# A change to a kernel

A Trainium2 kernel in raw Bass. Each change is traced through the code before it is run; then its result is given, and at the end why.

## The inputs

From the reference program:

~~~python
kernel_name = 'mk_flamingo_gated_d1_seqx_r4_573a83'
~~~

The reference program's inputs, by name, type and shape:

~~~text
x: float32 [16, 128, 256]
ctx_1024: float32 [16, 128, 256]
g_xattn: float32 [1]
g_ffn: float32 [1]
L0_xattn_Wq: float32 [256, 256]
L0_xattn_bq: float32 [256]
L0_xattn_Wk: float32 [256, 256]
L0_xattn_bk: float32 [256]
L0_xattn_Wv: float32 [256, 256]
L0_xattn_bv: float32 [256]
L0_xattn_Wo: float32 [256, 256]
L0_xattn_bo: float32 [256]
L0_ffn_Wg: float32 [256, 16]
L0_ffn_W1: float32 [16, 256, 512]
L0_ffn_b1: float32 [16, 512]
L0_ffn_W11: float32 [16, 256, 512]
L0_ffn_b11: float32 [16, 512]
L0_ffn_W2: float32 [16, 512, 256]
L0_ffn_b2: float32 [16, 256]
L0_ffn_Ws1: float32 [256, 1024]
L0_ffn_bs1: float32 [1024]
L0_ffn_Ws11: float32 [256, 1024]
L0_ffn_bs11: float32 [1024]
L0_ffn_Ws2: float32 [1024, 256]
L0_ffn_bs2: float32 [256]
~~~

## The kernel

This version passes the check below. Parts that the changes do not touch are left out, as marked.

~~~python
from contextlib import ExitStack
import concourse.bass as bass
from concourse import mybir
P = 128
F32 = mybir.dt.float32
F32R = mybir.dt.float32r
I32 = mybir.dt.int32
U32 = mybir.dt.uint32
ALU = mybir.AluOpType
ACT = mybir.ActivationFunctionType
AX = mybir.AxisListType
TILES = 16
D = 256
DC = D // P
CTX = 128
NH = 16
DH = D // NH
# ... lines 18 to 21 left out
E = 16
HID = 512
HC = HID // P
SHID = 1024
SC = SHID // P
HALVES = SHID // HID
EPS = 1e-5
SCALE = DH ** -0.5
PAIRS = TILES // 2
UNITS = 4
TOKENS = TILES * P
TOPK = 2
BLOCKS = (TOPK * TOKENS + E * (P - 1)) // P
ROWS = BLOCKS * P
XBUFS = 4
AHEAD = 6
LOOPED = (BLOCKS - 1 - AHEAD) // 4 * 4
# ... lines 39 to 44 stand in the diff
ZROWS = WSLOTS * DCOLS // D
ZDMAS = -(-BLOCKS // ZROWS)
GROUP = 4
PIECES = UNITS * (PAIRS - 4)
GATHERS = 8
NEXT_PIECES = 4
PAD = TILES // 2
EARLY = 2 * (PAIRS - 2)
C_ID, C_TRI, C_ONE, C_HM = 0, P, 2 * P, 3 * P
C_IE = C_HM + HG
C_IB = C_IE + E
C_IT = C_IB + BLOCKS
# ... lines 57 to 59 left out
def flamingo_layer(nc, x, ctx_t, attn_w, col_bias, bo, g_xattn, g_ffn, w_gate, up_w, down_w, expert_bias,
                   bs2, consts, out):
    es = ExitStack()
    with es:
        def sb(name, shape, dt=F32):
            return es.enter_context(nc.sbuf_tensor(name, shape, dt))
        def sem(name):
            return es.enter_context(nc.semaphore(name))
        sorted_x = nc.dram_tensor("sorted_x", (ROWS, D), F32, kind="Internal").ap()
        sorted_y = nc.dram_tensor("sorted_y", (ROWS, D), F32, kind="Internal").ap()
        big = es.enter_context(nc.psum_tensor("big", [P, 2, 2, 512], F32))
        mid = es.enter_context(nc.psum_tensor("mid", [P, 2, 512], F32))
        work = es.enter_context(nc.psum_tensor("work", [P, 512], F32))
        last = es.enter_context(nc.psum_tensor("last", [P, 512], F32))
        zbank = (last, work)
        const = sb("const", [P, CONSTS])
        ident = const[:, C_ID:C_ID + P]
        bias = sb("bias", [P, BIASES])
        tanh_g = sb("tanh_g", [P, 2])
        gates_in = sb("gates_in", [P, 2])
        x_all = sb("x_all", [P, TILES, D])
        xf_all = sb("xf_all", [P, TILES, D])
        xfT_hi = sb("xfT_hi", [P, DC, TOKENS], F32R)
        xfT_lo = sb("xfT_lo", [P, DC, TOKENS], F32R)
        bs2_bc = sb("bs2_bc", [P, D])
        u_hi = sb("u_hi", [P, USLOTS, UCOLS], F32R)
        u_lo = sb("u_lo", [P, USLOTS, UCOLS], F32R)
        dring = sb("dring", [P, WSLOTS, DCOLS])
# ... lines 88 to 93 stand in the diff
        idxf = sb("idxf", [P, TOPK, 2])
# ... lines 95 to 102 stand in the diff
        gate = sb("gate", [P, TOPK, TILES])
        gtmp = sb("gtmp", [P, 3, TILES])
# ... lines 105 to 111 stand in the diff
            taken[0] += cols
            assert taken[0] <= ARENA, taken[0]
            return arena[:, taken[0] - cols:taken[0]]
        kblk = part(2 * RH * CTX).rearrange("p (s h k) -> p s h k", s=2, h=RH)
        probs = part(2 * HG * CTX).rearrange("p (s h k) -> p s h k", s=2, h=HG)
        pT = part(2 * 4 * P).rearrange("p (g h q) -> p g h q", g=2, h=4)
        wqkvo = part(4 * DC * D).rearrange("p (w c n) -> p w c n", w=4, c=DC)
        vpad = part(2 * UNITS * HG * CW).rearrange("p (s u h c) -> p s u h c", s=2, u=UNITS, h=HG)
        xn = part(2 * D).rearrange("p (b n) -> p b n", b=2)
        xnT = part(DC * 2 * P).rearrange("p (c n) -> p c n", c=DC)
        ctxT = part(DC * 2 * CTX).rearrange("p (c n) -> p c n", c=DC)
# ... lines 123 to 143 stand in the diff
        d_hi, d_lo = u_hi[:, 0, 2 * 512:UCOLS], u_lo[:, 0, 2 * 512:UCOLS]
# ... lines 145 to 153 stand in the diff
        mv2 = sb("mv2", [P, 2, 2])
        ve1 = sb("ve1", [P, 2])
        ve2 = sb("ve2", [P, 2])
        rs1 = sb("rs1", [P, 2])
        rs2 = sb("rs2", [P, 2])
# ... lines 159 to 169 stand in the diff
        xfT_ps = sem("xfT_ps")
        xfT_ready = sem("xfT_ready")
        xnT_ps = sem("xnT_ps")
        xnT_ready = sem("xnT_ready")
        xsT_ready = sem("xsT_ready")
        const_loaded = sem("const_loaded")
        bias_loaded = sem("bias_loaded")
        x_head_loaded = sem("x_head_loaded")
        x_next_loaded = sem("x_next_loaded")
        x_loaded = sem("x_loaded")
# ... lines 180 to 196 left out
        xfT_hi_kept = sem("xfT_hi_kept")
        rows_hi = sem("rows_hi")
# ... lines 199 to 242 left out
        w_even = sem("w_even")
        w_odd = sem("w_odd")
        xs0_loaded = sem("xs0_loaded")
        xs1_loaded = sem("xs1_loaded")
        xs2_loaded = sem("xs2_loaded")
        xs3_loaded = sem("xs3_loaded")
        xs_loaded = (xs0_loaded, xs1_loaded, xs2_loaded, xs3_loaded)
        xs_ps = sem("xs_ps")
        up_ps = sem("up_ps")
# ... lines 252 to 254 left out
        g_ready = sem("g_ready")
        gt_ps = sem("gt_ps")
        down_ps = sem("down_ps")
        y_ready = sem("y_ready")
# ... lines 259 to 275 left out
        def chunk_used(engine, n):
# ... lines 277 to 279 left out
            else:
                engine.wait_ge(gs_used, (HC - 1) * h + c + 1)
        block = es.enter_context(nc.Block())
        LAST = PAIRS - 1
        @block.sync
        def _(sp):
            sp.dma_start(x_all[:, 0:2, :], x[:, 0:2, :]).then_inc(x_head_loaded, 16)
            sp.dma_start(const[:, :], consts).then_inc(const_loaded, 16)
            sp.dma_start(ctxT, ctx_t[0]).then_inc(ctx_loaded, 16)
            sp.dma_start(wqkvo[:, 0:2], attn_w[:, 0:2]).then_inc(qk_w_loaded, 16)
            sp.dma_start(bias[:, :], col_bias).then_inc(bias_loaded, 16)
            sp.dma_start(x_all[:, 2:4, :], x[:, 2:4, :]).then_inc(x_next_loaded, 16)
            sp.dma_start(wqkvo[:, 2:4], attn_w[:, 2:4]).then_inc(vo_w_loaded, 16)
            sp.dma_start(x_all[:, 4:TILES, :], x[:, 4:TILES, :]).then_inc(x_loaded, 16)
            sp.dma_start(bo_bc, bo.partition_broadcast(P)).then_inc(bo_loaded, 16)
            sp.dma_start(gates_in[:, 0:1], g_xattn.partition_broadcast(P)).then_inc(gate_in_loaded, 16)
            sp.dma_start(gates_in[:, 1:2], g_ffn.partition_broadcast(P)).then_inc(gate_in_loaded, 16)
            sp.wait_ge(wg_zero, 1)
            sp.dma_start(wg_pad[:, :, 0:E], w_gate).then_inc(wg_loaded, 16)
            def load_raw(i):
                sp.dma_start(raw[:, i % 2, :], up_w[i]).then_inc(raw_odd if i % 2 else raw_even, 16)
            def load_down(i):
                done = w_odd if i % 2 else w_even
                sp.dma_start(dring[:, i % WSLOTS, :], down_w[i]).then_inc(done, 16)
                if 0 < i <= E:
                    sp.dma_start(bring[:, i % WSLOTS, :], expert_bias[i - 1].partition_broadcast(P)).then_inc(done, 16)
            sp.wait_ge(exps_done, 1)
            sp.wait_ge(xs_zero, 1)
            for r in range(0, BLOCKS, ZROWS):
                n = min(ZROWS, BLOCKS - r)
                sp.dma_start(sorted_x[r * P:(r + n) * P, :].rearrange("(p t) n -> p t n", p=P),
                             dring[:, :, :].rearrange("p s (t n) -> p (s t) n", n=D)[:, 0:n, :]).then_inc(zeroed, 16)
            sp.wait_ge(ctx_loaded, 48)
            sp.wait_ge(zeroed, 16 * ZDMAS)
            sp.dma_start(raw_first, up_w[0]).then_inc(raw_first_loaded, 16)
            load_down(0)
            sp.dma_start(bs2_bc[:, :], bs2.partition_broadcast(P)).then_inc(w_even, 16)
            def keep_xf(j):
                for b in range(2):
                    sp.wait_ge(xf_ready, 2 * j + b + 1)
                    sp.dma_start(xf_all[:, 2 * j + b, :], xfs[:, b, :]).then_inc(xf_kept, 16)
            with sp.Fori(0, LAST - 1) as j:
                keep_xf(j)
            sp.wait_ge(split_done, 1)
            sp.dma_start(raw_first, up_w[1]).then_inc(raw_odd, 16)
            keep_xf(LAST - 1)
            sp.wait_ge(o_taken, TILES)
            load_raw(2)
            keep_xf(LAST)
            sp.wait_ge(split_done, 2)
            load_down(1)
            sp.wait_ge(w_even, 32)
            load_down(2)
            sp.wait_ge(scattered, 16 * TILES * TOPK)
            for b in range(XBUFS):
                sp.dma_start(xs[:, b, :], sorted_x[b * P:(b + 1) * P, :]).then_inc(xs_loaded[b], 16)
            sp.wait_ge(table_ready, 1)
            for i in range(3, ITEMS):
                sp.wait_ge(split_done, i - 1)
                load_raw(i)
                sp.wait_ge(w_odd if i % 2 else w_even, 32 * (i // 2))
                if i == 3:
                    sp.wait_ge(z_ps, TILES)
                else:
                    end = sp.value_load(blk_end[0:1, bass.ds(i - WSLOTS - 1, 1)], min_val=1, max_val=BLOCKS)
                    sp.wait_ge(y_ready, end)
                load_down(i)
        @block.tensor
        def _(pe):
            mm, tr = nc.tensor.matmul, nc.tensor.transpose
            def project_xnT(j, bank=work):
                pe.wait_ge(xn_ready, 2 * j + 2)
                for b in range(2):
                    for c in range(DC):
                        i = tr(bank[:, (2 * c + b) * P:(2 * c + b + 1) * P], xn[:, b, c * P:(c + 1) * P], ident)
                i.then_inc(xnT_ps, 1)
            def project(w, src, done, bank):
                for m in range(DC):
                    for c in range(DC):
                        i = mm(bank[:, m * 2 * P:(m + 1) * 2 * P], wqkvo[:, w, c, m * P:(m + 1) * P], src[:, c, :],
                               start=(c == 0), stop=(c == DC - 1))
                i.then_inc(done, 1)
            def project_k(j):
                pe.wait_ge(ctx_loaded, 16 * j + 16)
                project(1, ctxT, k_ps, work)
            def project_q(j, bank=work):
                pe.wait_ge(xnT_ready, j + 1)
                project(0, xnT, q_ps, bank)
            def project_v(j, bank=work):
                for b in range(2):
                    for c in range(DC):
                        i = mm(bank[:, b * D:(b + 1) * D], ctxT[:, c, b * CTX:(b + 1) * CTX], wqkvo[:, 2, c, :],
                               start=(c == 0), stop=(c == DC - 1))
                i.then_inc(v_ps, 1)
            def scores(j, u):
# ... lines 375 to 379 left out
                if not (isinstance(n, int) and n < 2):
                    pe.wait_ge(exps_done, n - 1)
                for r in range(RT):
                    strip = slice(r * P // RT, (r + 1) * P // RT)
                    i = mm(big[:, u % 2, r, :], qT[strip, m, b * P:(b + 1) * P],
# ... lines 385 to 425 left out
            def pair(j, slot, ahead, ahead2, behind):
                for u in range(UNITS):
                    if behind and u == 0:
                        pe.wait_ge(lg_taken, j - 1) if not isinstance(j, int) or j > 1 else pe.wait_ge(xnT_ready, j + 2)
# ... lines 430 to 434 left out
                    if behind and u == 1:
                        pe.wait_ge(kT_ready, DC * j + 2 * DC) if ahead else pe.wait_ge(o_taken, 2 * j - 1)
# ... lines 437 to 440 left out
                    if ahead2 and u == 3:
                        pe.wait_ge(xfT_ready, j) if behind else pe.wait_ge(v_copied, j + 2)
                        project_xnT(j + 2)
                    transpose_probs(j, u)
                    if ahead and u == 0:
                        pe.wait_ge(o_taken, 2 * j - 1) if behind else pe.wait_ge(xnT_ready, j + 2)
                        project_k(j + 1)
                    if ahead and u == 1:
                        pe.wait_ge(o_taken, 2 * j) if behind else pe.wait_ge(kT_ready, DC * j + 2 * DC)
                        project_q(j + 1)
                    if behind and u == 2:
                        pe.wait_ge(v_copied, j + 2) if ahead else pe.wait_ge(o_taken, 2 * j)
# ... lines 453 to 498 left out
            def shared_down(s, tiles=range(GROUP)):
                slot = (ITEMS - 1) % WSLOTS if s >= TILES // GROUP else 0
                for t in tiles:
# ... lines 502 to 504 left out
                    for c in range(HC):
                        if t == 0:
                            pe.wait_ge(gsh_ready, HC * s + c + 1)
# ... lines 508 to 514 left out
            pe.wait_ge(xfT_kept, 2)
# ... lines 516 to 523 left out
            mm(mid[:, 1, 0:E], const[:, C_ONE:C_ONE + P], run[:, 0, PAD + TILES - 1, :], start=True, stop=True).then_inc(totals_ps, 1)
            mm(mid[:, 0, 0:TILES * E], const[:, C_TRI:C_TRI + P], oh[:, PAD:, :].rearrange("p t e -> p (t e)"), start=True, stop=False)
            mm(mid[:, 0, 0:TILES * E], const[:, C_ONE:C_ONE + P], run[:, 0, PAD - 1:PAD + TILES - 1, :].rearrange("p t e -> p (t e)"),
               start=False, stop=True).then_inc(rank_ps, 1)
            shared_up(0, 3)
            pe.wait_ge(xfT_kept, 4)
# ... lines 530 to 533 left out
            pe.wait_ge(w_even, 32)
            shared_down(0)
            pe.wait_ge(xfT_kept, PAIRS)
# ... lines 537 to 540 left out
            def item_of(b):
                return pe.value_load(blk_item[0:1, bass.ds(b, 1)], min_val=1, max_val=E)
            def transpose_rows(b, q):
                pe.wait_ge(xs_loaded[q], 4 * (b - q) + 16)
                if not (isinstance(b, int) and b < 1):
                    pe.wait_ge(xsT_ready, b)
                for c in range(DC):
                    i = tr(work[:, c * P:(c + 1) * P], xs[:, q, c * P:(c + 1) * P], ident)
                i.then_inc(xs_ps, 1)
            def up(b, p):
                item = item_of(b)
                slot = pe.snap(item % USLOTS)
                pe.wait_ge(split_done, pe.snap(item + 1))
                pe.wait_ge(w_even, pe.snap(32 * (item // 2) + 32))
                pe.wait_ge(w_odd, pe.snap(32 * ((item + 1) // 2)))
                pe.wait_ge(xsT_ready, b + 1)
                if not (isinstance(b, int) and b < 2):
                    pe.wait_ge(h_taken, b - 1)
                for w in range(2):
                    for k in range(DC):
                        o = (w * DC + k) * HID
                        x_hi, x_lo = xsT_hi[:, p, k * P:(k + 1) * P], xsT_lo[:, p, k * P:(k + 1) * P]
                        mm(big[:, p, w, :], x_hi, u_hi[:, slot, o:o + HID], start=(k == 0), stop=False)
                        mm(big[:, p, w, :], x_hi, u_lo[:, slot, o:o + HID], start=False, stop=False)
                        i = mm(big[:, p, w, :], x_lo, u_hi[:, slot, o:o + HID], start=False, stop=(k == DC - 1))
                i.then_inc(up_ps, 1)
            def transpose_hidden(b, p):
                pe.wait_ge(g_ready, b + 1)
# ... lines 569 to 583 stand in the diff
            pe.wait_ge(z_taken, 3 * GROUP)
            def slot(n, q, rows, ahead):
                p = q % 2
                if ahead:
                    up(n + 1, 1 - p)
                if rows:
                    transpose_rows(n + 3, (q + 3) % XBUFS)
                transpose_hidden(n, p)
                down(n - 1, 1 - p)
            transpose_rows(0, 0)
# ... lines 594 to 603 left out
            for n in range(1, 5):
                slot(n, n % XBUFS, True, True)
            with pe.Fori(1, LOOPED // 4) as i:
                for q in range(1, 5):
                    slot(4 * i + q, q % XBUFS, True, True)
            for n in range(LOOPED + 1, BLOCKS - 1):
                slot(n, n % XBUFS, n + 3 < BLOCKS, True)
            pe.wait_ge(h_taken, BLOCKS)
            pe.wait_ge(split_done, ITEMS)
            shared_up(4, 0)
            transpose_hidden(BLOCKS - 1, (BLOCKS - 1) % 2)
            down(BLOCKS - 2, BLOCKS % 2)
            shared_up(4, 1)
            down(BLOCKS - 1, (BLOCKS - 1) % 2)
            def last_down(n):
                h, c = divmod(n, HC)
                pe.wait_ge(gs_lo_ready, n + 1)
                if n == 0:
                    pe.wait_ge(d_split, 1)
                    pe.wait_ge(g_ready, BLOCKS)
                    pe.wait_ge(xsT_ready, BLOCKS)
                    pe.wait_ge(gT_ready, BLOCKS)
                    pe.wait_ge(y_ready, BLOCKS)
                for t in range(GROUP):
# ... lines 628 to 630 left out
                    w_hi, w_lo = d_hi[:, c * D:(c + 1) * D], d_lo[:, c * D:(c + 1) * D]
                    mm(last_bank[t][:, 0:D], g_hi, w_hi, start=(c == 0), stop=False)
# ... lines 633 to 644 left out
        def _(act):
# ... lines 646 to 664 left out
            def copy_heads(j, u):
                n = 4 * j + u
                act.wait_ge(av_ready, n + 1)
                nc.scalar.activation(outT[:, u, :], last[:, 0:P], ACT.Identity, bias=bias[:, B_V + u % 2:B_V + u % 2 + 1]) \
# ... lines 669 to 672 left out
            def pair(j, ahead, ahead2):
                for u in range(UNITS):
# ... lines 675 to 677 left out
                    elif ahead:
# ... lines 679 to 687 left out
            with act.Fori(1, LAST - 1) as j:
# ... lines 689 to 692 left out
            for n in range(NEXT_PIECES):
                part = slice(n * UCOLS // NEXT_PIECES, (n + 1) * UCOLS // NEXT_PIECES)
                nc.scalar.activation(u_hi[:, 1, part], raw_first[:, part], ACT.Copy).then_inc(next_hi, 1)
            def shared_silu(s, c):
                n = HC * s + c
                o = B_S1 + HC * (s // (TILES // GROUP)) + c
# ... lines 699 to 701 left out
                nc.scalar.activation(sil[:, c % 2, :], big[:, c % 2, 0, :], ACT.Silu, bias=bias[:, o:o + 1]) \
                    .then_inc(silu_ready, 1)
            for s in range(4):
                for c in range(HC):
                    shared_silu(s, c)
            act.wait_ge(gate_exp_in, 1)
            nc.scalar.activation(gtmp[:, 1, :], gtmp[:, 0, :], ACT.Exp).then_inc(gate_exp, 1)
            def silu(b, p):
                act.wait_ge(h1_ready, b + 1)
                if isinstance(b, int) and b < 1:
                    act.wait_ge(z_taken, 4 * GROUP - 1)
                else:
                    act.wait_ge(g_ready, b)
                nc.scalar.activation(last[:, :], hb1[:, p, :], ACT.Silu).then_inc(s_ready, 1)
            def copy_hidden(b, p):
# ... lines 717 to 732 stand in the diff
                if store:
# ... lines 734 to 743 stand in the diff
            with act.Fori(1, LOOPED // 4) as i:
# ... lines 745 to 751 stand in the diff
                if n >= 2:
                    chunk_used(act, n - 2)
                nc.scalar.activation(gs_hi[:, n % 2, :], gshT[:, h % 2, c, :], ACT.Copy).then_inc(gs_hi_ready, 1)
            for n in range(4 * HC):
                shared_silu(4 + n // HC, n % HC)
                if n < 2:
                    store_rows(BLOCKS - 2 + n, (BLOCKS + n) % 2)
                round_hidden(n)
            for t in range(TILES):
                act.wait_ge(combined, t + 1)
# ... lines 762 to 765 left out
        def _(dve):
# ... lines 767 to 775 left out
            def norm_var(src, mv, ve, b, done):
                carry()
                link(v.bn_stats(stats[:, b, :], src))
                carry()
                link(v.bn_aggr(mv[:, b, :], stats[:, b, :]))
                v.tensor_scalar(ve[:, b:b + 1], mv[:, b, 1:2], EPS, None, ALU.add).then_inc(done, 1)
            def ln1_stats(j, b):
                norm_var(x_all[:, 2 * j + b, :], mv1, ve1, b, ln1_var)
            def ln1_apply(j, b):
                dve.wait_ge(ln1_rstd, 2 * j + b + 1)
                if not (isinstance(j, int) and j < 1):
                    dve.wait_ge(xnT_ps, j)
                v.tensor_scalar(xn[:, b, :], x_all[:, 2 * j + b, :], mv1[:, b, 0:1], rs1[:, b:b + 1],
                                ALU.subtract, ALU.mult).then_inc(xn_ready, 1)
            def add_attention(j, b, bank=work):
# ... lines 791 to 793 left out
                v.scalar_tensor_tensor(out=x_all[:, n, :], in0=bank[:, 0:D], scalar=tanh_g[:, 0:1], in1=x_all[:, n, :],
                                       op0=ALU.mult, op1=ALU.add).then_inc(o_taken, 1)
# ... lines 796 to 799 left out
            def ln2_apply(j, b):
# ... lines 801 to 804 left out
                v.tensor_scalar(xfs[:, b, :], x_all[:, n, :], mv2[:, b, 0:1], rs2[:, b:b + 1],
                                ALU.subtract, ALU.mult).then_inc(xf_ready, 1)
# ... lines 807 to 829 left out
            def copy_q(j, bank=work):
# ... lines 831 to 833 left out
                for m in range(DC):
                    v.tensor_scalar(qT[:, m, :], bank[:, m * 2 * P:(m + 1) * 2 * P], bias[:, B_Q + m:B_Q + m + 1], SCALE,
                                    ALU.add, ALU.mult).then_inc(qT_ready, 1)
# ... lines 837 to 842 left out
            def copy_xfT(j):
                dve.wait_ge(xfT_ps, j + 1)
                if not (isinstance(j, int) and j < 1):
                    dve.wait_ge(lg_ps, j)
                    dve.wait_ge(xfT_kept, j)
                v.tensor_copy(xfT[:, :, :].rearrange("p c n -> p (c n)"), work[:, :]).then_inc(xfT_ready, 1)
# ... lines 849 to 869 left out
            def count_early():
                link(marks(0, EARLY))
                src, cur, step = oh, 1, 1
                while step < EARLY:
                    link(v.tensor_tensor(run[:, cur, PAD:PAD + EARLY, :], src[:, PAD:PAD + EARLY, :],
                                         src[:, PAD - step:PAD + EARLY - step, :], ALU.add))
                    src, cur, step = run[:, cur], 1 - cur, 2 * step
# ... lines 877 to 884 left out
            def pair(j, slot, ahead, behind, ahead2):
                for u in range(UNITS):
# ... lines 887 to 910 left out
                    if ahead and u == 2:
# ... lines 912 to 914 left out
                    if behind and u == 2:
# ... lines 916 to 918 left out
                    if behind and u == 3:
                        choose_copy(j - 1)
                        choose(j - 1)
            v.memset(oh[:, 0:PAD, :], 0.0)
            v.memset(run[:, :, 0:PAD, :], 0.0)
            v.memset(pre[:, :, :], 0.0)
            v.memset(mhalf[:, :], -0.5).then_inc(half_ready, 1)
# ... lines 926 to 932 left out
            copy_xnT(0, mid[:, 0, :])
# ... lines 934 to 938 left out
            copy_q(0, last)
            dve.wait_ge(vpad_zero, 1)
            copy_v(0, 0, mid[:, 1, :])
# ... lines 942 to 949 left out
            pair(0, 0, True, False, True)
            pair(1, 1, True, True, True)
            before = links[0]
            LINKS = 2 * (2 * 2 + 2 * 2 + 4)
            with dve.Fori(1, LAST // 2) as i:
                base[0] = (i - 1) * LINKS
                for q in range(2):
                    pair(2 * i + q, q, True, True, True)
            assert links[0] - before == LINKS, links[0] - before
            base[0] = (LAST // 2 - 2) * LINKS
# ... lines 960 to 969 stand in the diff
                for c in chunks:
                    n = HC * s + c
                    o = B_S11 + HC * (s // (TILES // GROUP)) + c
                    dve.wait_ge(silu_ready, n + 1)
                    if 2 <= s < 6:
                        dve.wait_ge(z_ps, GROUP * (s - 1))
                    v.scalar_tensor_tensor(out=gshT[:, s % 2, c, :], in0=big[:, c % 2, 1, :], scalar=bias[:, o:o + 1],
                                           in1=sil[:, c % 2, :], op0=ALU.add, op1=ALU.mult).then_inc(gsh_ready, 1)
            def add_shared(s, tiles=range(GROUP)):
                h, g = divmod(s, TILES // GROUP)
                for t in tiles:
# ... lines 981 to 986 left out
                    v.scalar_tensor_tensor(out=x_all[:, tile, :], in0=bank[:, 0:D], scalar=tanh_g[:, 1:2],
                                           in1=x_all[:, tile, :], op0=ALU.mult, op1=ALU.add).then_inc(z_taken, 1)
                    dve.wait_ge(z_taken, n + 1)
            for b in range(2):
                add_attention(LAST, b, last if b else work)
# ... lines 992 to 1001 left out
            v.tensor_tensor(gtmp[:, 0, :], top2[:, 1, :], top2[:, 0, :], ALU.subtract).then_inc(gate_exp_in, 1)
            shared_hidden(0, [2])
            def r3(i):
                return rt[:, i, :].rearrange("p (t e) -> p t e", t=TILES)
            ROUND = float(1 << 23)
            AT = E // 2
            dve.wait_ge(totals_ps, 1)
            link(v.tensor_scalar(cnt[:, 0, :], mid[:, 1, 0:E], P / 2 - 0.5, 1.0 / P, ALU.add, ALU.mult))
            link(v.tensor_scalar(cnt[:, 1, :], cnt[:, 0, :], ROUND, None, ALU.add))
            link(v.tensor_scalar(pre[:, 0, AT:], cnt[:, 1, :], -ROUND, 1.0, ALU.add, ALU.max))
            cur, step = 0, 1
            while step < E:
                link(v.tensor_tensor(pre[:, 1 - cur, AT:], pre[:, cur, AT:], pre[:, cur, AT - step:AT + E - step], ALU.add))
                cur, step = 1 - cur, 2 * step
            ends, starts = pre[:, cur, AT:], pre[:, cur, AT - 1:AT + E - 1]
            dve.wait_ge(rank_ps, 1)
            ins = v.scalar_tensor_tensor(out=r3(0), in0=starts.unsqueeze(1).to_broadcast([P, TILES, E]), scalar=float(P),
                                         in1=mid[:, 0, 0:TILES * E].rearrange("p (t e) -> p t e", t=TILES), op0=ALU.mult, op1=ALU.add)
# ... lines 1020 to 1022 left out
            prod = rt[:, 1:1 + TOPK, :].rearrange("p k (t e) -> p k t e", t=TILES)
            link(v.tensor_tensor(prod, chosen[:, :, :, :], r3(0).unsqueeze(1).to_broadcast([P, TOPK, TILES, E]), ALU.mult))
            link(v.tensor_reduce(pos_f[:, :, :].rearrange("p k t -> p (k t)"), prod.rearrange("p k t e -> p (k t) e"), AX.X, ALU.add))
            v.tensor_copy(pos[:, :, :], pos_f[:, :, :]).then_inc(pos_ready, 1)
            shared_hidden(1, [0])
            v.tensor_copy(blk_end[:, :], ends)
            link(v.tensor_tensor(blk_cmp[:, :, :], ends.unsqueeze(1).to_broadcast([P, BLOCKS, E]),
                                 const[:, C_IB:C_IB + BLOCKS].unsqueeze(2).to_broadcast([P, BLOCKS, E]), ALU.is_le))
            link(v.tensor_reduce(blk_f[:, :], blk_cmp[:, :, :], AX.X, ALU.add))
            v.tensor_scalar(blk_item[:, :], blk_f[:, :], float(E - 1), 1.0, ALU.min, ALU.add).then_inc(table_ready, 1)
            def next_lo(n):
                part = slice(n * UCOLS // NEXT_PIECES, (n + 1) * UCOLS // NEXT_PIECES)
                dve.wait_ge(next_hi, n + 1)
                return v.tensor_tensor(u_lo[:, 1, part], raw_first[:, part], u_hi[:, 1, part], ALU.subtract)
# ... lines 1037 to 1041 left out
            dve.wait_ge(w_even, 32)
            add_shared(0)
            shared_hidden(2, range(HC))
            add_shared(1)
            shared_hidden(3, range(HC))
# ... lines 1047 to 1050 left out
            dve.wait_ge(gate_exp, 1)
            link(v.tensor_scalar(gtmp[:, 2, :], gtmp[:, 1, :], 1.0, None, ALU.add))
            link(v.reciprocal(gtmp[:, 0, :], gtmp[:, 2, :]))
            link(v.tensor_scalar(gate[:, 0, :], gtmp[:, 0, :], tanh_g[:, 1:2], None, ALU.mult))
            v.tensor_tensor(gate[:, 1, :], gate[:, 0, :], gtmp[:, 1, :], ALU.mult).then_inc(gates_ready, 1)
            def slot_of(b):
                item = dve.value_load(blk_item[0:1, bass.ds(b, 1)], min_val=1, max_val=E)
                return dve.snap(item % WSLOTS)
            def add_biases(b, p):
                slot = slot_of(b)
                dve.wait_ge(up_ps, b + 1)
# ... lines 1062 to 1081 stand in the diff
                if ahead:
                    add_biases(n + 1, 1 - p)
                if rows:
                    copy_rows(n + 3, 1 - p)
# ... lines 1086 to 1091 stand in the diff
            hidden(0, 0)
# ... lines 1093 to 1098 stand in the diff
                for q in range(1, 5):
                    slot(4 * i + q, q % XBUFS, True, True)
            for n in range(LOOPED + 1, BLOCKS):
                slot(n, n % XBUFS, n + 3 < BLOCKS, n + 1 < BLOCKS)
            def keep_rest(n):
                h, c = divmod(n, HC)
                dve.wait_ge(gs_hi_ready, n + 1)
# ... lines 1106 to 1111 stand in the diff
                n, yg = t % GATHERS, yg_b if t >= GATHERS else yg_a
                dve.wait_ge(gathered[t // GROUP], 32 * GROUP)
                link(v.scalar_tensor_tensor(out=x_all[:, t, :], in0=yg[:, n, 0, :], scalar=gate[:, 0, t:t + 1], in1=x_all[:, t, :],
                                            op0=ALU.mult, op1=ALU.add))
                v.scalar_tensor_tensor(out=x_all[:, t, :], in0=yg[:, n, 1, :], scalar=gate[:, 1, t:t + 1], in1=x_all[:, t, :],
                                       op0=ALU.mult, op1=ALU.add).then_inc(combined, 1)
            dve.wait_ge(gates_ready, 1)
            dve.wait_ge(bs2_added, TILES // GROUP)
            keep_rest(1)
            tiles_at = {6: (0, 1), 7: (2, 3), 9: (4, 5), 11: (6, 7), 12: (8, 9, 10), 13: (11,), 14: (12, 13), 15: (14, 15)}
            for n in range(2, 4 * HC):
                h, c = divmod(n, HC)
# ... lines 1124 to 1135 left out
        def _(pool):
            g = nc.gpsimd
            def rstd1(j, b):
                pool.wait_ge(ln1_var, 2 * j + b + 1)
                if not (isinstance(j, int) and j < 1):
                    pool.wait_ge(xn_ready, 2 * j)
                g.tensor_tensor(rs1[:, b:b + 1], ve1[:, b:b + 1], mhalf[:, :], ALU.pow).then_inc(ln1_rstd, 1)
            def rstd2(j, b):
                pool.wait_ge(ln2_var, 2 * j + b + 1)
                if not (isinstance(j, int) and j < 1):
                    pool.wait_ge(xf_ready, 2 * j)
                g.tensor_tensor(rs2[:, b:b + 1], ve2[:, b:b + 1], mhalf[:, :], ALU.pow).then_inc(ln2_rstd, 1)
            def spread_keys(j, u):
# ... lines 1149 to 1152 left out
                if not (isinstance(n, int) and n < 2):
                    pool.wait_ge(scores_ready, n - 1)
                g.tensor_tensor(kblk[:, u % 2, :, :],
                                kT[:, m, b * CTX:(b + 1) * CTX].unsqueeze(1).to_broadcast([P, RH, CTX]),
                                head_mask[:, :].unsqueeze(2).to_broadcast([P, RH, CTX]), ALU.mult) \
                    .then_inc(kblk_ready, 1)
            def bias_x(j):
                pool.wait_ge(xn_ready, 2 * j + 2)
                rows = x_all[:, bass.ds(2 * j, 2), :]
                g.tensor_tensor(rows, rows, bo_g.unsqueeze(1).to_broadcast([P, 2, D]), ALU.add).then_inc(x_biased, 1)
            def normalise(j, u):
                n = 4 * j + u
                pool.wait_ge(rinv_ready, n + 1)
                g.tensor_tensor(probs[:, u % 2, :, :], probs[:, u % 2, :, :],
                                rinv[:, u % 2, :].unsqueeze(2).to_broadcast([P, HG, CTX]), ALU.mult).then_inc(probs_ready, 1)
            def keep_xfT(j):
                pool.wait_ge(xfT_ready, j + 1)
                part = bass.ds(2 * P * j, 2 * P)
                g.tensor_tensor(xfT_hi[:, :, part], xfT[:, :, :], const[:, C_ONE:C_ONE + 1].unsqueeze(2).to_broadcast([P, DC, 2 * P]),
                                ALU.mult).then_inc(xfT_hi_kept, 1)
                pool.wait_ge(xfT_hi_kept, j + 1)
                g.tensor_tensor(xfT_lo[:, :, part], xfT[:, :, :], xfT_hi[:, :, part], ALU.subtract).then_inc(xfT_kept, 1)
# ... lines 1175 to 1181 left out
            def pair(j, ahead, behind, ahead2, split_first=None):
                for u in range(UNITS):
# ... lines 1184 to 1189 left out
                    elif ahead:
                        normalise(j + 1, 0)
                    if behind and u < 2:
# ... lines 1193 to 1198 left out
                    if behind and u == 3:
# ... lines 1200 to 1204 left out
            g.memset(dring[:, :, :], 0.0).then_inc(xs_zero, 1)
# ... lines 1206 to 1210 left out
            g.tensor_tensor(head_mask[:, :], const[:, C_HM:C_HM + RH], const[:, C_HM + RH:C_HM + HG], ALU.add).then_inc(mask_ready, 1)
# ... lines 1212 to 1217 left out
            g.tensor_tensor(bo_g, bo_bc, tanh_g[:, 0:1].to_broadcast([P, D]), ALU.mult).then_inc(bo_ready, 1)
# ... lines 1219 to 1222 left out
            with pool.Fori(2, LAST - 2) as j:
# ... lines 1224 to 1226 left out
            pair(LAST, False, True, False)
            for b in range(2):
                rstd2(LAST, b)
            keep_xfT(LAST)
            pool.wait_ge(pos_ready, 1)
            pool.wait_ge(xf_kept, 16 * TILES)
            pool.wait_ge(zeroed, 16 * ZDMAS)
            for t in range(TILES):
                for k in range(TOPK):
                    g.indirect_dma_start(out=sorted_x, out_offset=bass.IndirectOffsetOnAxis(ap=pos[:, k, t:t + 1], axis=0),
# ... lines 1237 to 1246 stand in the diff
                end = pool.value_load(blk_end[0:1, bass.ds(i - USLOTS - 1, 1)], min_val=1, max_val=BLOCKS)
# ... lines 1248 to 1257 stand in the diff
            pool.wait_ge(z_taken, TILES)
            for t in range(0, TILES, GROUP):
                rows = x_all[:, t:t + GROUP, :]
                g.tensor_tensor(rows, rows, bs2_bc[:, :].unsqueeze(1).to_broadcast([P, GROUP, D]), ALU.add).then_inc(bs2_added, 1)
            pool.wait_ge(up_ps, BLOCKS)
            pool.wait_ge(w_odd, 32 * (ITEMS // 2 - 1) + 16)
            g.tensor_copy(d_hi, dring[:, (ITEMS - 1) % WSLOTS, :]).then_inc(d_hi_done, 1)
            pool.wait_ge(d_hi_done, 1)
            g.tensor_tensor(d_lo, dring[:, (ITEMS - 1) % WSLOTS, :], d_hi, ALU.subtract).then_inc(d_split, 1)
            pool.wait_ge(y_st_even, 16 * ((BLOCKS + 1) // 2))
            pool.wait_ge(y_st_odd, 16 * (BLOCKS // 2))
            for t in range(TILES):
                yg = yg_b if t >= GATHERS else yg_a
                for k in range(TOPK):
                    g.indirect_dma_start(out=yg[:, t % GATHERS, k, :], out_offset=None, in_=sorted_y,
                                         in_offset=bass.IndirectOffsetOnAxis(ap=pos[:, k, t:t + 1], axis=0)) \
                        .then_inc(gathered[t // GROUP], 16)
                if t % GROUP == GROUP - 1:
                    pool.wait_ge(gathered[t // GROUP], 16 * TOPK * GROUP)
def kernel(x, ctx_1024, g_xattn, g_ffn, L0_xattn_Wq, L0_xattn_bq, L0_xattn_Wk, L0_xattn_bk, L0_xattn_Wv, L0_xattn_bv,
# ... lines 1278 to 1282 left out
    def rows(w):
# ... lines 1284 to 1287 left out
    attn_w = np.stack([rows(np.asarray(w).T) for w in (L0_xattn_Wq, L0_xattn_Wk, L0_xattn_Wv, L0_xattn_Wo)], axis=1)
    col_bias = np.concatenate([cols(v) for v in (L0_xattn_bq, L0_xattn_bk, L0_xattn_bv, L0_ffn_bs1, L0_ffn_bs11)], axis=1)
    def expert_rows(w):
        w = np.asarray(w)
        return w.reshape(E, w.shape[1] // P, P, w.shape[2]).transpose(0, 2, 1, 3).reshape(E, P, -1)
    expert_up = np.concatenate([expert_rows(w) for w in (L0_ffn_W1, L0_ffn_W11)], axis=2)
    halves = [slice(h * HID, (h + 1) * HID) for h in range(HALVES)]
    half_up = [np.concatenate([rows(np.asarray(w)[:, h]).reshape(P, -1) for w in (L0_ffn_Ws1, L0_ffn_Ws11)], axis=1) for h in halves]
    half_down = [rows(np.asarray(L0_ffn_Ws2)[h]).reshape(P, -1) for h in halves]
# ... lines 1297 to 1305 left out
    consts[:, C_IE:C_IE + E] = np.arange(E)
# ... lines 1307 to 1325 left out
~~~

## The check

Each version is built for the chip and then run in the instruction-level simulator with its race detector on. The run must end, and the outputs must be finite and agree with the reference within bounds. A version can fail by a data race, a semaphore race, a deadlock, NaN or inf, wrong values, a read of memory that it has not written, or a refusal by the build. The simulator fills memory that was never written with NaN and refuses most reads of bytes that still belong to an earlier tile.

## Change 1, to the kernel above

~~~diff
--- before.py
+++ after.py
@@ -39,6 +39,7 @@
 ITEMS = E + 2
 USLOTS = 2
 WSLOTS = 3
+DSLOTS = 2
 UCOLS = 2 * DC * HID
 DCOLS = HC * D
 BCOLS = 2 * HID + D
@@ -88,6 +89,9 @@
         bring = sb("bring", [P, WSLOTS, BCOLS])
         xsT_hi = sb("xsT_hi", [P, 2, D], F32R)
         xsT_lo = sb("xsT_lo", [P, 2, D], F32R)
+        gT_hi = sb("gT_hi", [P, 2, HC, P], F32R)
+        gT_lo = sb("gT_lo", [P, 2, HC, P], F32R)
+        dx = sb("dx", [P, DSLOTS, HC, 2 * D], F32R)
         logits = sb("logits", [P, 2, E])
         top8 = sb("top8", [P, 2, 8])
         idx8 = sb("idx8", [P, 2, 8], U32)
@@ -95,8 +99,9 @@
         chosen = sb("chosen", [P, TOPK, TILES, E])
         top2 = sb("top2", [P, TOPK, TILES])
         cnt = sb("cnt", [P, 2, E])
-        oh = sb("oh", [P, PAD + TILES, E])
-        run = sb("run", [P, 2, PAD + TILES, E])
+        MARKS = (PAD + TILES) * E
+        oh = bring[:, 1, 0:MARKS].rearrange("p (t e) -> p t e", e=E)
+        run = bring[:, 1, MARKS:3 * MARKS].rearrange("p (i t e) -> p i t e", i=2, e=E)
         pre = sb("pre", [P, 2, E // 2 + E])
         pos_f = sb("pos_f", [P, TOPK, TILES])
         pos = sb("pos", [P, TOPK, TILES], U32)
@@ -105,7 +110,7 @@
         blk_f = sb("blk_f", [P, BLOCKS])
         blk_item = sb("blk_item", [P, BLOCKS], I32)
         blk_end = sb("blk_end", [P, E], I32)
-        ARENA = 16128
+        ARENA = 11264
         arena = sb("arena", [P, ARENA])
         taken = [0]
         def part(cols):
@@ -123,21 +128,18 @@
         qT = part(DC * 2 * P).rearrange("p (c n) -> p c n", c=DC)
         kT = part(DC * 2 * CTX).rearrange("p (c n) -> p c n", c=DC)
         outT = part(UNITS * P).rearrange("p (u q) -> p u q", u=UNITS)
-        bo_bc = part(D)
-        bo_g = part(D)
+        bo_bc, bo_g = bring[:, 0, 0:D], bring[:, 0, D:2 * D]
         taken[0] = 0
         gshT = part(2 * HC * 512).rearrange("p (s c n) -> p s c n", s=2, c=HC)
-        sil = part(2 * 512).rearrange("p (s n) -> p s n", s=2)
-        rt = part(4 * TILES * E).rearrange("p (i n) -> p i n", i=4)
+        hb1 = part(2 * HID).rearrange("p (s n) -> p s n", s=2)
+        sil = hb1
+        rt = part(3 * TILES * E).rearrange("p (i n) -> p i n", i=3)
         blk_cmp = part(BLOCKS * E).rearrange("p (b e) -> p b e", e=E)
-        taken[0] -= (4 * TILES + BLOCKS) * E
-        blocks_at = taken[0]
-        hb1 = part(2 * HID).rearrange("p (s n) -> p s n", s=2)
+        blocks_end = taken[0]
+        taken[0] -= (3 * TILES + BLOCKS) * E
         hb11 = part(2 * HID).rearrange("p (s n) -> p s n", s=2)
-        gg = part(2 * HID).rearrange("p (s n) -> p s n", s=2)
-        gT = part(2 * HID).rearrange("p (s c n) -> p s c n", s=2, c=HC)
-        xs = part(XBUFS * D).rearrange("p (s n) -> p s n", s=XBUFS)
         ysb = part(2 * D).rearrange("p (s n) -> p s n", s=2)
+        assert taken[0] >= blocks_end
         raw = part(2 * UCOLS).rearrange("p (s n) -> p s n", s=2)
         gs_hi = u_hi[:, 0, 0:2 * 512].rearrange("p (s n) -> p s n", s=2)
         gs_lo = u_lo[:, 0, 0:2 * 512].rearrange("p (s n) -> p s n", s=2)
@@ -145,9 +147,11 @@
         last_bank = (last, work, mid[:, 0, :], mid[:, 1, :])
         raw_first = dring[:, 1:WSLOTS, :].rearrange("p s n -> p (s n)")
         yg_a = xf_all[:, :, :].rearrange("p (t k) n -> p t k n", k=TOPK)
-        yg_b = arena[:, blocks_at:blocks_at + GATHERS * TOPK * D].rearrange("p (t k n) -> p t k n", t=GATHERS, k=TOPK)
-        xfs = sb("xfs", [P, 2, D])
-        xfT = sb("xfT", [P, DC, 2 * P])
+        yg_b = raw.rearrange("p s n -> p (s n)").rearrange("p (t k n) -> p t k n", t=GATHERS, k=TOPK)
+        rows = sb("rows", [P, XBUFS * D])
+        xfs = rows[:, 0:2 * D].rearrange("p (b n) -> p b n", b=2)
+        xfT = rows[:, 2 * D:].rearrange("p (c n) -> p c n", c=DC)
+        xs = rows[:, :].rearrange("p (s n) -> p s n", s=XBUFS)
         wg_pad = sb("wg_pad", [P, DC, P])
         stats = sb("stats", [P, 2, 6])
         mv1 = sb("mv1", [P, 2, 2])
@@ -159,11 +163,16 @@
         mhalf = sb("mhalf", [P, 1])
         carrier = sb("carrier", [P, 1])
         pool_mark = sb("pool_mark", [P, 1])
+        down_mark = sb("down_mark", [P, 1])
         head_mask = sb("head_mask", [P, RH])
         nmax = sb("nmax", [P, 2, HG])
         rsum = sb("rsum", [P, 2, HG])
         rinv = sb("rinv", [P, 2, HG])
         gT_ready = sem("gT_ready")
+        gT_hi_ready = sem("gT_hi_ready")
+        down_hi = sem("down_hi")
+        down_split = sem("down_split")
+        y_begun = sem("y_begun")
         kT_ready = sem("kT_ready")
         qT_ready = sem("qT_ready")
         xfT_kept = sem("xfT_kept")
@@ -569,15 +578,18 @@
                 if not (isinstance(b, int) and b < 1):
                     pe.wait_ge(gT_ready, b)
                 for c in range(HC):
-                    i = tr(mid[:, 0, c * P:(c + 1) * P], gg[:, p, c * P:(c + 1) * P], ident)
+                    i = tr(mid[:, 0, c * P:(c + 1) * P], hb11[:, p, c * P:(c + 1) * P], ident)
                 i.then_inc(gt_ps, 1)
             def down(b, p):
-                slot = pe.snap(item_of(b) % WSLOTS)
+                item = item_of(b)
+                slot = pe.snap(item % DSLOTS)
+                pe.wait_ge(down_split, item)
                 pe.wait_ge(gT_ready, b + 1)
                 if not (isinstance(b, int) and b < 1):
                     pe.wait_ge(y_ready, b)
                 for c in range(HC):
-                    i = mm(mid[:, 1, 0:D], gT[:, p, c, :], dring[:, slot, c * D:(c + 1) * D], start=(c == 0), stop=(c == HC - 1))
+                    mm(mid[:, 1, :], gT_hi[:, p, c, :], dx[:, slot, c, :], start=(c == 0), stop=False)
+                    i = mm(mid[:, 1, 0:D], gT_lo[:, p, c, :], dx[:, slot, c, 0:D], start=False, stop=(c == HC - 1))
                 i.then_inc(down_ps, 1)
             pe.wait_ge(table_ready, 1)
             pe.wait_ge(rank_taken, 1)
@@ -717,16 +729,23 @@
                 act.wait_ge(gt_ps, b + 1)
                 if not (isinstance(b, int) and b < 2):
                     act.wait_ge(down_ps, b - 1)
-                nc.scalar.activation(gT[:, p, :, :].rearrange("p c n -> p (c n)"), mid[:, 0, :], ACT.Copy).then_inc(gT_ready, 1)
+                nc.scalar.activation(gT_hi[:, p, :, :].rearrange("p c n -> p (c n)"), mid[:, 0, :], ACT.Copy).then_inc(gT_hi_ready, 1)
+            def round_rows(b, p):
+                act.wait_ge(xs_ps, b + 1)
+                if not (isinstance(b, int) and b < 2):
+                    act.wait_ge(up_ps, b - 1)
+                nc.scalar.activation(xsT_hi[:, p, :], work[:, 0:D], ACT.Copy).then_inc(rows_hi, 1)
             def load_rows(b, q):
                 act.wait_ge(xs_ps, b - XBUFS + 1)
                 act.dma_start(xs[:, q, :], sorted_x[bass.ds(b * P, P), :]).then_inc(xs_loaded[q], 16)
             def store_rows(b, p):
                 act.wait_ge(y_ready, b + 1)
                 act.dma_start(sorted_y[bass.ds(b * P, P), :], ysb[:, p, :]).then_inc(y_st_odd if p else y_st_even, 16)
-            def slot(n, q, rows, store, ahead):
+            def slot(n, q, rows, store, ahead, behind=True):
                 if rows:
                     load_rows(n + AHEAD, (q + AHEAD) % XBUFS)
+                if behind:
+                    round_rows(n + 3, 1 - q % 2)
                 if ahead:
                     silu(n + 1, 1 - q % 2)
                 copy_hidden(n, q % 2)
@@ -734,10 +753,14 @@
                     store_rows(n - 2, q % 2)
             act.wait_ge(scattered, 16 * TILES * TOPK)
             load_rows(4, 0)
+            round_rows(0, 0)
             load_rows(5, 1)
+            round_rows(1, 1)
             silu(0, 0)
             load_rows(6, 2)
+            round_rows(2, 0)
             silu(1, 1)
+            round_rows(3, 1)
             copy_hidden(0, 0)
             for n in range(1, 5):
                 slot(n, n % XBUFS, True, n > 1, True)
@@ -745,7 +768,7 @@
                 for q in range(1, 5):
                     slot(4 * i + q, q % XBUFS, True, True, True)
             for n in range(LOOPED + 1, BLOCKS):
-                slot(n, n % XBUFS, n + AHEAD < BLOCKS, True, n + 1 < BLOCKS)
+                slot(n, n % XBUFS, n + AHEAD < BLOCKS, True, n + 1 < BLOCKS, n + 3 < BLOCKS)
             def round_hidden(n):
                 h, c = divmod(n, HC)
                 act.wait_ge(gsh_ready, TILES + n + 1)
@@ -960,10 +983,8 @@
             pair(LAST - 1, 0, True, True, False)
             pair(LAST, 1, False, True, False)
             def copy_rows(b, p):
-                dve.wait_ge(xs_ps, b + 1)
                 if not (isinstance(b, int) and b < 2):
                     dve.wait_ge(up_ps, b - 1)
-                v.tensor_copy(xsT_hi[:, p, :], work[:, 0:D]).then_inc(rows_hi, 1)
                 dve.wait_ge(rows_hi, b + 1)
                 v.tensor_tensor(xsT_lo[:, p, :], work[:, 0:D], xsT_hi[:, p, :], ALU.subtract).then_inc(xsT_ready, 1)
             def shared_hidden(s, chunks):
@@ -1062,20 +1083,28 @@
                 if not (isinstance(b, int) and b < 2):
                     dve.wait_ge(s_ready, b - 1)
                     dve.wait_ge(g_ready, b - 1)
+                    dve.wait_ge(gt_ps, b - 1)
                 v.tensor_tensor(hb1[:, p, :], big[:, p, 0, :], bring[:, slot, 0:HID], ALU.add).then_inc(h1_ready, 1)
                 v.tensor_tensor(hb11[:, p, :], big[:, p, 1, :], bring[:, slot, HID:2 * HID], ALU.add).then_inc(h_taken, 1)
             def hidden(b, p):
                 dve.wait_ge(s_ready, b + 1)
                 dve.wait_ge(h_taken, b + 1)
+                v.tensor_tensor(hb11[:, p, :], last[:, :], hb11[:, p, :], ALU.mult).then_inc(g_ready, 1)
+            def round_rest(b, p):
+                dve.wait_ge(gT_hi_ready, b + 1)
                 if not (isinstance(b, int) and b < 2):
-                    dve.wait_ge(gt_ps, b - 1)
-                v.tensor_tensor(gg[:, p, :], last[:, :], hb11[:, p, :], ALU.mult).then_inc(g_ready, 1)
+                    dve.wait_ge(down_ps, b - 1)
+                v.tensor_tensor(gT_lo[:, p, :, :].rearrange("p c n -> p (c n)"), mid[:, 0, :],
+                                gT_hi[:, p, :, :].rearrange("p c n -> p (c n)"), ALU.subtract).then_inc(gT_ready, 1)
             def add_out_bias(b, p):
                 slot = slot_of(b)
                 dve.wait_ge(down_ps, b + 1)
                 if not (isinstance(b, int) and b < 2):
                     dve.wait_ge(y_st_odd if p else y_st_even, 8 * (b - p))
-                v.tensor_tensor(ysb[:, p, :], mid[:, 1, 0:D], bring[:, slot, 2 * HID:BCOLS], ALU.add).then_inc(y_ready, 1)
+                v.tensor_tensor(ysb[:, p, :], mid[:, 1, 0:D], bring[:, slot, 2 * HID:BCOLS], ALU.add).then_inc(y_begun, 1)
+            def add_out_rest(b, p):
+                dve.wait_ge(y_begun, b + 1)
+                v.tensor_tensor(ysb[:, p, :], mid[:, 1, D:2 * D], ysb[:, p, :], ALU.add).then_inc(y_ready, 1)
             dve.wait_ge(table_ready, 1)
             def slot(n, q, rows, ahead):
                 p = q % 2
@@ -1086,6 +1115,8 @@
                 if ahead:
                     hidden(n + 1, 1 - p)
                 add_out_bias(n - 1, 1 - p)
+                round_rest(n, p)
+                add_out_rest(n - 1, 1 - p)
             add_biases(0, 0)
             add_shared(3, range(1, GROUP))
             copy_rows(2, 0)
@@ -1093,6 +1124,7 @@
             add_biases(1, 1)
             copy_rows(3, 1)
             hidden(1, 1)
+            round_rest(0, 0)
             for n in range(1, 5):
                 slot(n, n % XBUFS, True, True)
             with dve.Fori(1, LOOPED // 4) as i:
@@ -1106,6 +1138,7 @@
                 v.tensor_tensor(gs_lo[:, n % 2, :], gshT[:, h % 2, c, :], gs_hi[:, n % 2, :], ALU.subtract).then_inc(gs_lo_ready, 1)
             shared_hidden(4, [0])
             add_out_bias(BLOCKS - 1, (BLOCKS - 1) % 2)
+            add_out_rest(BLOCKS - 1, (BLOCKS - 1) % 2)
             keep_rest(0)
             shared_hidden(4, [1])
             def combine(t):
@@ -1237,10 +1270,19 @@
                                          in_=xf_all[:, t, :], in_offset=None).then_inc(scattered, 16)
                 if t % GROUP == GROUP - 1:
                     pool.wait_ge(scattered, 16 * TOPK * (t + 1))
+            def split_down(i, slot, ring):
+                src = dring[:, ring, :].rearrange("p (c n) -> p c n", c=HC)
+                g.tensor_copy(dx[:, slot, :, 0:D], src).then_inc(down_hi, 1)
+                pool.wait_ge(down_hi, i)
+                g.tensor_tensor(dx[:, slot, :, D:2 * D], src, dx[:, slot, :, 0:D], ALU.subtract).then_inc(down_split, 1)
+            pool.wait_ge(w_odd, 32)
+            split_down(1, 1, 1)
             pool.wait_ge(raw_even, 16)
             pool.wait_ge(sh_ps, HC * TILES // GROUP)
             pool.wait_ge(split_done, 2)
             split(PIECES, raw[:, 0, :], 0, 0, 1)
+            pool.wait_ge(w_even, 64)
+            split_down(2, 0, 2)
             pool.wait_ge(table_ready, 1)
             def split_expert(i, slot):
                 pool.wait_ge(raw_odd if slot else raw_even, 8 * i + (8 if slot else 0))
@@ -1248,10 +1290,17 @@
                 pool.wait_ge(up_ps, end)
                 g.tensor_tensor(pool_mark[:, :], mhalf[:, :], mhalf[:, :], ALU.mult)
                 split(PIECES + i - 2, raw[:, slot, :], slot, 0, 1)
-            with pool.Fori(0, (E - 2) // 2) as i:
-                split_expert(2 * i + 3, 1)
-                split_expert(2 * i + 4, 0)
-            split_expert(ITEMS - 1, 1)
+            def split_next_down(i, slot, ring):
+                end = pool.value_load(blk_end[0:1, bass.ds(i - DSLOTS - 1, 1)], min_val=1, max_val=BLOCKS)
+                pool.wait_ge(down_ps, end)
+                g.tensor_tensor(down_mark[:, :], mhalf[:, :], mhalf[:, :], ALU.mult)
+                pool.wait_ge(w_odd if slot else w_even, 16 * i + (16 if slot else 32))
+                g.tensor_tensor(pool_mark[:, :], mhalf[:, :], mhalf[:, :], ALU.mult)
+                split_down(i, slot, ring)
+            split_expert(3, 1)
+            for i in range(3, E + 1):
+                split_expert(i + 1, (i + 1) % USLOTS)
+                split_next_down(i, i % DSLOTS, i % WSLOTS)
             pool.wait_ge(w_even, 32)
             g.tensor_tensor(bs2_bc[:, :], bs2_bc[:, :], tanh_g[:, 1:2].to_broadcast([P, D]), ALU.mult).then_inc(bs2_ready, 1)
             pool.wait_ge(bs2_ready, 1)
~~~

### Trace

1. The diff in order.
 - `DSLOTS = 2`; new F32R tiles `gT_hi`, `gT_lo`, `dx`.
 - `oh`/`run` move into `bring[:, 1]`, `bo_bc`/`bo_g` into `bring[:, 0]`.
 - `ARENA` 16128 to 11264; `sil` becomes `hb1`, `rt` has 3 rows, `gg`/`gT` go, `yg_b` lies on `raw`.
 - `rows` holds `xfs`, `xfT` and `xs`.
 - New `down_mark` and semaphores `gT_hi_ready`, `down_hi`, `down_split`, `y_begun`.
 - PE: transposes `hb11`; `down` uses `dx`, N=512 in `mid[:, 1]`.
 - ACT: `copy_hidden` writes `gT_hi`; `round_rows` takes over the `xsT_hi` copy.
 - DVE: `hidden` in place; `round_rest`, `add_out_rest` added.
 - Pool: `split_down`, `split_next_down`; the `Fori` is unrolled.

2. Space. Words per partition: six 4096-word tiles (`x_all`, `xf_all`, `xfT_hi/lo`, `u_hi/lo`) 24576; `bs2_bc` 256; `dring` 3072; `bring` 3840; `xsT` 1024; `gT` 2048; `dx` 4096; arena 11264; `rows` 1024; `chosen` 512; `wg_pad` 256. That is 51968. Constants near 471 and small tiles near 544 give about 52983 words, 211932 bytes. Against about 212,800 about 900 bytes remain, some 500 after 32-byte padding. `CONSTS` is left out, so the sum is close but fits.

3. Arena. Second use: 4096 + 1024 + 1536 + 4096 = 10752. First use without `vpad` is 9216, with `RH` 4 and `HG` 8 inferred from the shapes; `CW` is left out, and 32 gives exactly 11264. `rt` plus `blk_cmp` is 768 + 752 = 1520, under the 1536 of `hb11` and `ysb`, so the new assert holds. `yg_b` needs 8*2*256 = 4096, which is `raw`. Printed uses of `rt` touch rows 0 to 2.

4. `bring` aliases. `3*MARKS` = 1152, within BCOLS = 1280. Could `load_down(1)` overwrite `oh` while PE still reads it? It follows `split_done` 2, which fits the `next_lo` pieces on DVE (the increment is left out), after DVE passed `rank_ps` and `totals_ps`. Slot 0 is first loaded at i = 3, since `0 < i <= E` skips i = 0; that load waits `z_ps` TILES, long after `bias_x`. Slots 1, 2, 0 serve items 1, 2, 3. Closed.

5. `sil = hb1`. DVE's last read of `sil`, in `shared_hidden(3, ...)`, precedes `add_biases(0, 0)` on the same queue, and ACT's write was awaited by `silu_ready`. In the tail ACT writes `sil` after its own `silu(46)`. What orders both pairs is waits: PE's `shared_down(3)` waits `gsh_ready` 16 and DVE waits its `z_ps` before `add_biases(0, 0)`; ACT's `copy_hidden(46)` waits `gt_ps` 47, which follows `g_ready` and so `s_ready`. Closed.

6. `rows`. Can `xs` land while `xfs` or `xfT` is still read? `xs` loads wait `scattered` in full; the scatters follow `xf_kept` 16*TILES, so the `xfs` copies are finished. PE's logits reads precede `pos_ready`. The last `keep_xfT(LAST)` subtract reads `xfT` on Pool before Pool issues the scatters, without Pool waiting on `xfT_kept`. The Trainium skill's GPSIMD page warns that cores are not barriers to each other. Between them lie waits on `pos_ready`, `xf_kept`, 32 scatters and full completion. Only Pool program order closes this access; it stays a small risk.

7. `split_down` counts. `w_odd` reaches 32 after item 1; `w_even` is 32 after item 0 plus `bs2`, 64 after item 2. For i = 3, `16*i + 16` = 64; i = 4 gives 96; i = 16 gives 288 = 9*32. `down_hi` is waited to i, one increment per item. Exact, and the loader's own wait prevents a further DMA filling the count.

8. Reuse of `dx` and `dring`. `split_next_down(3)` writes slot 1 after `down_ps` reaches `blk_end[0]`, item 1's end; i = 4 uses `blk_end[1]`. `load_down(4)` replaces ring 1 after `y_ready` reaches item 1's end; that needs `down`, which waits `down_split >= item`. Every item has at least one block through `ALU.max` 1.0. Closed.

9. Deadlock with one block per item: PE slot n issues `up(n+1)` for item n+2 before `down(n-1)` for item n. Pool reaches `split_expert(n+2)` after `split_next_down(n)`, which needs `down_ps >= n-2`, done in slot n-2, and `load_down(n)`, gated by `y_ready` of item n-3. `load_raw(n+2)` follows `load_down(n+1)`, gated by item n-2's `y_ready`, which DVE gives in its slot n-2. No cycle.

10. Work bank. `round_rows(b)` waits `xs_ps` b+1, then `copy_rows(b)` waits `rows_hi` b+1, then `transpose_rows(b+1)` waits `xsT_ready`. Old `xsT_hi[p]` readers: PE by `up_ps >= b-1`, DVE through `xsT_ready` and the later `xs_ps`. The prologue: ACT rounds 0, 1, runs `silu(0)`, rounds 2, runs `silu(1)`, rounds 3. DVE's `copy_rows(2)` needs round 2, after `silu(0)`, whose `z_taken` 15 DVE supplied earlier. `copy_rows(3)` needs `silu(1)`, which needs `hidden(0)` and `add_biases(1)`, both earlier on DVE. PE and DVE prologue lines are partly left out, but no cycle shows. The tail, BLOCKS = 47 and LOOPED = 40, rounds through n = 43, row 46.

11. Banks `mid`. ACT reads bank 0, DVE waits `gT_hi_ready`, PE's next transpose waits `gT_ready` b. In bank 1 the first matmul clears and writes 512 columns; the second adds onto 0:256; later c add. The upper half has no final `stop`, but by the PSUM page `last_mm` has no observable effect on hardware. `add_out_bias` reads 0:D, `add_out_rest` waits `y_begun` and adds D:2D with one PSUM input; `down` waits `y_ready`. The sum is hi·hi + lo·hi + hi·lo, accurate enough.

12. `hb11[p]` in place: `h_taken` gates the read, `gt_ps >= b-1` gates rewriting after the transpose. `gT_hi`/`gT_lo` rewrites wait `down_ps >= b-1`. In slot n, `round_rest(n)` needs `copy_hidden(n)`, needing `transpose_hidden(n)`, which precedes `down(n-1)` on PE; no cycle.

13. Gathers into `yg_b` on `raw`: Pool's wait for all `y_st` implies `down(46)`, issued after PE waited `split_done` ITEMS, so the last read of `raw` is over.

14. Every traced count and reuse closes. The riskiest new access is `xs` over `xfT`, closed by Pool order and full `scattered`; space is the other narrow place. A pass is forecast.

Verdict before the run: it passes the check (chance of passing: 73 in 100).

### Result

The version failed with a data race.

~~~text
RaceCondition: Single-core race (core 0)
WRITE(rows) without proper synchronization with prior op READ(rows) which is Pool instruction #160, but this WRITE is only synchronized with Pool instructions through #159. The current op is SDMA packets on HWDGE queue of SP (qSPDynamicHW) engines 0,1,2,3,4,5,6,7,8,9,10,11,12,13,14,15 (#43 on engine 0).
Prior Instruction I-7413 :  PL TensorTensor wait:S[xfT_hi_kept]>=8 out=[dt.float32r@xfT_lo_set+1792:[[4096, 128], [2048, 2], [1, 256]]] in=[dt.float32@rows_set+512:[[1024, 128], [1, 512]], dt.float32r@xfT_hi_set+1792:[[4096, 128], [2048, 2], [1, 256]]] op=AluOpType.subtract  update:S[xfT_kept]++1
Current Instruction I-126 :  SP DMACopy out=[dt.float32@rows_set+512:[[1024, 128], [1, 256]]] in=[dt.float32@sorted_x_set+65536:[[256, 128], [1, 256]]] queue=qSPDynamicHW mode=Copy oob_is_err=True cce_op=AluOpType.bypass single_packet=False ant_dge_precooked=True  update:S[xs2_loaded]+=16
~~~

## Why change 1 failed

Another version passed the same check. Against the failing version:

~~~diff
--- before.py
+++ after.py
@@ -340,6 +340,7 @@
             sp.wait_ge(w_even, 32)
             load_down(2)
             sp.wait_ge(scattered, 16 * TILES * TOPK)
+            sp.wait_ge(xfT_kept, PAIRS)
             for b in range(XBUFS):
                 sp.dma_start(xs[:, b, :], sorted_x[b * P:(b + 1) * P, :]).then_inc(xs_loaded[b], 16)
             sp.wait_ge(table_ready, 1)
~~~

The message names the pair. Pool #160 is the `xfT_lo` subtract in `keep_xfT(LAST)`, which reads `xfT` and then raises `xfT_kept` to 8. Against it stands SP's `xs[:, 2, :]` load. The change put both in `rows`: `xfT = rows[:, 2 * D:]` starts at word 512, as does `xs` slot 2; slot 3 covers the second half.

SP waits `scattered` at full count. The scatters stand after #160 in Pool's program, but Pool never waits on its completion. Pool's own `xfT_hi_kept` wait covers the preceding multiply, hence "through #159". In the passing kernel `xfT` was its own tile and `xs` lay in the arena.

The GPSIMD page gives the ground: consecutive Pool instructions are no barrier between Q7 cores, and completion does not hold back the next Pool instruction, so the scatters' being issued after the subtract does not show it complete. The message asks for order between SP's write and this Pool read: the write is synchronized with Pool only through #159. The added `sp.wait_ge(xfT_kept, PAIRS)`, 8 of 8, waits for the subtract's own increment, so it cures the race. ACT's later loads follow through `xs_ps`.

On a chip (not run) the damage would be fresh rows read into `xfT_lo`. A lagging core is possible by that page, yet 32 scatters and their completions lie between; no page settles whether the lag can last so long.

The trace in hindsight. Step 6 found the exact pair and misjudged it. It wrote that `xfT` is read "without Pool waiting on `xfT_kept`", cited the Q7 warning, and still held that "Only Pool program order closes this access". Program order on Pool closes nothing of the kind. The waits it listed, on `pos_ready`, `xf_kept` and the full count of `scattered`, count other instructions' completions; none is raised by the subtract or after a wait on it. Step 14 repeats the error with "closed by Pool order and full `scattered`".

The printed code showed it: `.then_inc(xfT_kept, 1)` is the subtract's own completion signal, and the one printed wait for it at full count stands on PE, not on SP before the `xs` loop. PE's wait orders PE and whatever later waits on PE's signals; by the message, SP's load is not among those.

Recounts of the space sum (51968 words), the `down_split` and `w_even` counts, BLOCKS 47 and LOOPED 40 agree with the code; the build also got past the space question, since the run reached the race check.

To carry over. When a buffer is laid over one that a Pool instruction still reads, find on the path to the new writer a wait that shows that instruction complete, such as one on its own completion semaphore; a later Pool DMA's completion does not by itself stand in for it.
